# A change to a kernel

A Trainium2 kernel in raw Bass. Each change is traced through the code before it is run; then its result is given, and at the end why.

## The inputs

From the reference program:

~~~python
kernel_name = 'mk_seq_preln_d1_jaxref_r8_32d78f'
~~~

The reference program's inputs, by name, type and shape:

~~~text
L0_attn_inputs: float32 [8, 512, 128]
L0_attn_ln1_g: float32 [128]
L0_attn_ln1_b: float32 [128]
L0_attn_Wq: float32 [128, 16, 8]
L0_attn_Wk: float32 [128, 16, 8]
L0_attn_Wv: float32 [128, 16, 8]
L0_attn_Whq: float32 [16, 8, 32]
L0_attn_Whk: float32 [16, 8, 32]
L0_attn_Wo: float32 [16, 8, 128]
L0_attn_ln2_g: float32 [128]
L0_attn_ln2_b: float32 [128]
L0_attn_W1: float32 [128, 512]
L0_attn_b1: float32 [512]
L0_attn_W2: float32 [512, 128]
L0_attn_b2: float32 [128]
L0_ffn_wqkv: float32 [2, 128, 1536]
L0_ffn_q_scale: float32 [2, 64]
L0_ffn_k_scale: float32 [2, 64]
L0_ffn_wo: float32 [2, 512, 128]
L0_ffn_ln_g: float32 [2, 128]
L0_ffn_ln_b: float32 [2, 128]
L0_ffn_w1: float32 [2, 128, 682]
L0_ffn_b1: float32 [2, 682]
L0_ffn_w2: float32 [2, 341, 128]
L0_ffn_b2: float32 [2, 128]
~~~

## The kernel

This version passes the check below. Parts that the changes do not touch are left out, as marked.

~~~python
from contextlib import ExitStack
import numpy as np
import concourse.bass as bass
from concourse import mybir
ALU = mybir.AluOpType
ACT = mybir.ActivationFunctionType
AX = mybir.AxisListType
F32 = mybir.dt.float32
F16 = mybir.dt.float16
BF16 = mybir.dt.bfloat16
P = 128
B, S, D = 8, 512, 128
DEPTH = 2
TPB = S // P
NT = B * TPB
H, DH, NB = 16, 8, 32
MLP = 512
SHIFT = 64.0
UNITS = 8
SLOTS = 4 * UNITS
LEAD_SCORES = 1
LEAD_MAX = 12
LEAD_PREP = 49
TILE_SLOTS = 8
# ... lines 25 to 33 stand in the diff
def in_range(x, count):
    return x if 0 <= x < count else None
def every(n, period, count):
    return n // period if n % period == 0 and 0 <= n // period < count else None
def streams(n):
    return {
        "scores": in_range(n + LEAD_SCORES, B * SLOTS),
        "max": in_range(n + LEAD_MAX, B * SLOTS),
        "exp": in_range(n, B * SLOTS),
        "pv": every(n - 2, 2, B * 16),
        "out": every(n - UNITS, UNITS, B * 4),
        "heads_out": every(n - UNITS - 2, UNITS, B * 4),
        "shift": every(n + 3, UNITS, B * 4),
        "att_t": every(n - SLOTS - 6, SLOTS, B),
        "proj": every(n - SLOTS - 8, SLOTS, B),
        "stats": every(n - SLOTS - 9, SLOTS, B),
    }
def tile_at_step(n, step):
    return every(n + LEAD_PREP - step, TILE_SLOTS, NT)
def bench_uses(n):
    early, late = [], []
    for uses, step, x in ((early, "qkv", tile_at_step(n, 2)),
                          (early, "clk", tile_at_step(n, 4)),
                          (early, "clq", tile_at_step(n, 6)),
                          (early, "proj", every(n - SLOTS - 7, SLOTS, B)),
                          (late, "heads_out", every(n - UNITS - 1, UNITS, B * 4)),
                          (late, "shift", every(n + 4, UNITS, B * 4)),
                          (late, "att_t", every(n - SLOTS - 5, SLOTS, B)),
                          (late, "xn", tile_at_step(n, -8))):
        if x is not None:
            uses.append((step, x))
    return early, late
STACK_PARTS = ((1, 0), (0, 0), (1, 1), (0, 1))
BENCH_BANKS = 3
BENCH_ORDER, BENCH_BANK, BENCH_BEFORE, BENCH_LAST = {}, {}, {}, {}
# ... lines 69 to 75 stand in the diff
def over_slots(slot):
    for n in range(FIRST_SLOT, LAST_SLOT):
        slot(n)
def before(use):
    return BENCH_BEFORE[use]
def bank_of(use):
    return BENCH_BANK[use]
def build(nc, a, debug=None):
    with ExitStack() as ctx:
        a["semaphores"] = ctx
        def sb(name, shape, dt=F32, c=ctx):
            return c.enter_context(nc.sbuf_tensor(name, shape, dt))
        X = sb("X", [P, NT, D])
        Z = sb("Z", [P, NT, D])
        R1 = sb("R1", [P, NT])
        stats = sb("stats", [P, NT, 6])
        XT = sb("XT", [P, B, S])
        mlp_w = mlp_weights(nc, a, ctx)
        layer_w = early_layer_weights(nc, a, ctx)
        clustered_attention(nc, a, X, Z, XT, R1, stats, mlp_w, layer_w["early_loads"])
        late_layer_weights(nc, a, ctx, layer_w)
        layer_w["ident"] = mlp_w["ident"]
        local_layers(nc, a, X, XT, Z[:].rearrange("p (b t) d -> p b (t d)", b=B), layer_w)
def _np_of(dtype):
    return mybir.dt.np(dtype)
def layouts(inputs):
    i = {k: np.ascontiguousarray(v) for k, v in inputs.items()}
    eye = np.zeros((P, P), np.float32)
    eye[np.arange(P), np.arange(P)] = 1
    def hash_blocks(w):
        out = np.zeros((H, DH, H, NB), np.float32)
        for h in range(H):
            out[h, :, h, :] = w[h]
        return out.reshape(P, H * NB)
    a = {
        "x": i["L0_attn_inputs"], "ident": eye, "ident16": eye.astype(np.float16),
        "wq": i["L0_attn_Wq"].reshape(P, P), "wk": i["L0_attn_Wk"].reshape(P, P),
        "wv": i["L0_attn_Wv"].reshape(P, P),
        "wqT": np.ascontiguousarray(i["L0_attn_Wq"].reshape(P, P).T),
        "wkT": np.ascontiguousarray(i["L0_attn_Wk"].reshape(P, P).T),
        "whq": hash_blocks(i["L0_attn_Whq"]), "whk": hash_blocks(i["L0_attn_Whk"]),
        "wo": i["L0_attn_Wo"].reshape(P, P),
        "ln1_g": i["L0_attn_ln1_g"].reshape(P, 1), "ln1_b": i["L0_attn_ln1_b"].reshape(P, 1),
    }
    swap = np.r_[LD // 2:LD, 0:LD // 2]
    gains = np.stack([np.stack([g, g[:, swap]], 1) for g in (i["L0_ffn_q_scale"], i["L0_ffn_k_scale"])], 1)
    def chunks(v):
        out = np.zeros((DEPTH, P, 2, len(HC)), np.float32)
        for side in range(2):
            for n, (c, m) in enumerate(HC):
                out[:, :m, side, n] = v[:, side * HID + c:side * HID + c + m]
        return out.reshape(DEPTH, P, -1)
    a |= {
        "mlp_w1": i["L0_attn_W1"], "mlp_w2": i["L0_attn_W2"],
        "mlp_b1": np.ascontiguousarray(i["L0_attn_b1"].reshape(MLP // P, P).T),
        "ln2_g": i["L0_attn_ln2_g"].reshape(P, 1), "ln2_b": i["L0_attn_ln2_b"].reshape(P, 1),
        "mlp_b2_rows": np.ascontiguousarray(np.broadcast_to(i["L0_attn_b2"], (P, D))),
        "identb": eye.astype(_np_of(BF16)), "band": band_mask().astype(_np_of(BF16)),
        "mean_of": np.full((P, P), 1.0 / D, np.float32),
        "wqkv": i["L0_ffn_wqkv"], "lwo": i["L0_ffn_wo"], "rot": rotary_tables(),
        "gains": np.ascontiguousarray(np.broadcast_to(gains.reshape(DEPTH, 1, -1), (DEPTH, P, 4 * LD))),
        "fw1": i["L0_ffn_w1"], "fb1": chunks(i["L0_ffn_b1"]),
        "fln": np.ascontiguousarray(np.stack([i["L0_ffn_ln_g"], i["L0_ffn_ln_b"]], 2)),
        "fb2": i["L0_ffn_b2"].reshape(DEPTH, P, 1), "fw2": i["L0_ffn_w2"],
    }
    return a
def mlp_weights(nc, a, ctx):
    def sb(name, shape):
        return ctx.enter_context(nc.sbuf_tensor("mlp_" + name, shape, F32))
    w = {"ident": sb("ident", [P, P]), "w1": sb("w1", [P, MLP]), "w2": sb("w2", [P, MLP // P, D]),
         "b1": sb("b1", [P, MLP // P]), "ln2": sb("ln2", [P, 2]), "b2_rows": sb("b2_rows", [P, D])}
    w["loads"] = [(w["ident"][:], a["ident"]), (w["w1"][:], a["mlp_w1"]),
                  (w["w2"][:], a["mlp_w2"].rearrange("(c p) d -> p c d", p=P)), (w["b1"][:], a["mlp_b1"]),
                  (w["ln2"][:, 0:1], a["ln2_g"]), (w["ln2"][:, 1:2], a["ln2_b"]),
                  (w["b2_rows"][:], a["mlp_b2_rows"])]
    return w
def early_layer_weights(nc, a, ctx):
# ... lines 153 to 175 left out
def clustered_attention(nc, a, X, Z, XT, R1, stats, weights, early_loads):
    mlp_loads = weights["loads"]
    with ExitStack() as ctx:
# ... lines 179 to 207 left out
        prob = sb("prob", [P, 4, 4, S])
        heads_raw = sb("heads_raw", [P, S])
        inv_sum = sb("inv_sum", [P, TPB, 4])
        att_tok = sb("att_tok", [P, TPB, H, DH])
        att_T = sb("att_T", [P, S])
        scores_ps = ps("scores_ps", [P, 2, S])
        max_ps = ps("max_ps", [P, 2, S])
        heads_ps = ps("heads_ps", [P, S])
        bench_ps = ps("bench", [P, BENCH_BANKS, S])
        in_stats = sb("in_stats", [P, NT, 6])
        moments = sb("in_moments", [P, NT, 2])
        dev, r0, var1 = sb("in_dev", [P, NT]), sb("in_r0", [P, NT]), sb("in_var1", [P, NT])
        dev1, minus_mean = sb("in_dev1", [P, NT]), sb("in_minus_mean", [P, NT])
        eps = sb("in_eps", [P, 2])
        loads = [(ident[:], a["ident"]), (ident16[:], a["ident16"]),
                 (w_qkv[:, 0, :], a["wq"]), (w_qkv[:, 1, :], a["wk"]), (w_qkv[:, 2, :], a["wv"]),
                 (w_qT[:, 0, :], a["wqT"]), (w_qT[:, 1, :], a["wkT"]),
                 (w_hash[:, 0, :], a["whq"]), (w_hash[:, 1, :], a["whk"]),
                 (w_o[:], a["wo"]), (ln1[:, 0:1], a["ln1_g"]), (ln1[:, 1:2], a["ln1_b"])] + mlp_loads
        loaded = [sem(f"in_loaded{b}") for b in range(B)]
        stats_done, moments_done, eps_set = sem("in_stats_done"), sem("in_moments_done"), sem("in_eps_set")
        dev_done, dev1_done = sem("in_dev_done"), sem("in_dev1_done")
        r0_done, r0_sq_done, var1_done = sem("in_r0_done"), sem("in_r0_sq_done"), sem("in_var1_done")
        r1_done, minus_mean_done = sem("in_r1_done"), sem("in_minus_mean_done")
        first_z_made, z_made = sem("first_z_made"), sem("z_made")
        w_loaded, folded, w_cl_made = sem("w_loaded"), sem("folded"), sem("w_cl_made")
        cleared, constants_set = sem("cleared"), sem("constants_set")
        bench_filled = sem("bench_filled")
        proj_added = sem("proj_added")
        xn_made = sem("xn_made")
        xnT_made = sem("xnT_made")
        qkv_made = sem("qkv_made")
        cl_max_made = [sem(f"cl_max_made{side}") for side in range(2)]
        cl_sub_made = [sem(f"cl_sub_made{side}") for side in range(2)]
        cl_exp_made = [sem(f"cl_exp_made{side}") for side in range(2)]
        cl_half_made = [sem(f"cl_half_made{side}") for side in range(2)]
        cl_quarter_made = [sem(f"cl_quarter_made{side}") for side in range(2)]
        cl_sum_made = [sem(f"cl_sum_made{side}") for side in range(2)]
        cl_inv_made = [sem(f"cl_inv_made{side}") for side in range(2)]
        cl_share_made = [sem(f"cl_share_made{side}") for side in range(2)]
        hi_made = [sem(f"hi_made{side}") for side in range(2)]
        lo_made = [sem(f"lo_made{side}") for side in range(2)]
        v_made = sem("v_made")
        stack_made = {(side, half): sem(f"stack_made_{side}{half}") for side, half in STACK_PARTS}
        max_scored = sem("max_scored")
        max_made = sem("max_made")
        shift_made = sem("shift_made")
        shift_row_made = sem("shift_row_made")
        shift_placed = sem("shift_placed")
        mlp_ident, w1, w2, b1, ln2, b2_rows = (weights[x] for x in ("ident", "w1", "w2", "b1", "ln2", "b2_rows"))
        room = stack[:, 0].rearrange("p s h q -> p (s h q)").bitcast(F32)
        hid = room[:, 0:2 * MC * S].rearrange("p (a c q) -> p a c q", a=2, c=MC)
        y, yT, base, w = (room[:, 2 * MC * S + i * 2 * S:2 * MC * S + (i + 1) * 2 * S].rearrange(
            "p (a q) -> p a q", a=2) for i in range(4))
        y, base, w = (x.rearrange("p a (t d) -> p a t d", t=TPB) for x in (y, base, w))
        mlp_eps, power = sb("mlp_eps", [P, 2, TPB]), sb("mlp_power", [P, TPB])
        in_moments = sb("mlp_in_moments", [P, NT, 2])
        in_var, in_inv, in_shift = (sb("mlp_in_" + x, [P, NT]) for x in ("var", "inv", "shift"))
        out_stats, out_moments = sb("mlp_out_stats", [P, 2, TPB, 6]), sb("mlp_out_moments", [P, 2, TPB, 2])
        out_var, out_inv, out_shift = (sb("mlp_out_" + x, [P, 2, TPB]) for x in ("var", "inv", "shift"))
        early_loaded = sem("early_loaded")
        powers_set, tok_stats_done = sem("powers_set"), sem("tok_stats_done")
        in_moments_done, in_var_done, in_inv_done, in_shift_done = (
            sem("mlp_in_" + x) for x in ("moments", "var", "inv", "shift"))
        y_made, turned, yT_made = sem("mlp_y_made"), sem("mlp_turned"), sem("mlp_yT_made")
        h_filled, h_made = sem("mlp_h_filled"), sem("mlp_h_made")
        o_filled, added = sem("mlp_o_filled"), sem("mlp_added")
        base_half, base_made = sem("mlp_base_half"), sem("mlp_base_made")
        out_stats_done, out_moments_done, out_var_done, out_inv_done, out_shift_done = (
            sem("mlp_out_" + x) for x in ("stats", "moments", "var", "inv", "shift"))
        w_made, out_turned, XT_made = sem("mlp_w_made"), sem("mlp_out_turned"), sem("mlp_XT_made")
        def tiles(buf, b):
            return buf[:, b * TPB:(b + 1) * TPB, :]
        def batch_or_none(b):
            return b if 0 <= b < B else None
        def mlp_at(n):
            return (n - MLP_SLOT) // MLP_STEPS - 1, (n - MLP_SLOT) % MLP_STEPS
        def run(slot):
# ... lines 286 to 294 stand in the diff
        heads_moved = sem("heads_moved")
        inv_made = sem("inv_made")
        att_made = sem("att_made")
        att_T_made = sem("att_T_made")
        block = ctx.enter_context(nc.Block())
        def pairs(ap):
            return ap.rearrange("p (a e) n -> p a e n", e=2)
        def in_stack(side, features, at, width, copies):
            runs = [[width, copies], [1, width]] if copies > 1 else [[1, width]]
            return bass.AP(stack_tok[:].tensor, side * H * P + (96 if features else 0) + at,
                           [[2 * H * P, P], [2 * P, H // 2], [32 if features else P + 32, 2]] + runs)
        def inverse_of(side):
            return cl_inv[:, side, :].unsqueeze(2).to_broadcast([P, H, NB])
        def features_of(x, side):
            return pairs(qkv[:, x % 2, side].rearrange("p (h f) -> p h f", f=DH))
        def share_of(x, side):
            return cl[:, x % 2, side].rearrange("p (h n) -> p h n", n=NB)
        def skipped(side):
            return TPB if side == 0 else 0
        @block.tensor
        def _(pe):
            pe.wait_ge(w_loaded, 16 * len(loads))
            for i in range(2):
                nc.tensor.matmul(max_ps[:, i, :], w_qT[:, i, :], w_hash[:, i, :],
                                 start=True, stop=True).then_inc(folded, 1)
            def bench_is_free(use):
                if before(use) is not None:
                    bench_is_read(before(use))
            def bench_is_read(use):
                step, x = use
                if step == "xn":
                    pe.wait_ge(xnT_made, x + 1)
                elif step == "qkv":
                    pe.wait_ge(qkv_made, x + 1)
                elif step in ("clq", "clk"):
                    pe.wait_ge(cl_sub_made[step == "clk"], x + 1)
                elif step == "heads_out":
                    pe.wait_ge(att_made, x + 1)
                elif step == "att_t":
                    pe.wait_ge(att_T_made, x + 1)
                elif step == "proj":
                    pe.wait_ge(proj_added, x + 1)
                elif step == "shift":
                    pe.wait_ge(shift_row_made, x + 1)
            def make_scores(u):
                par, g, kt, pr = u // SLOTS % 2, u // UNITS % 4, u % UNITS // 2, u % 2
                if u % UNITS == 0:
                    pe.wait_ge(shift_placed, 32 * (u // UNITS + 1))
                if u > 0:
                    pe.wait_ge(exp_made, u)
                for i in range(2):
                    h = 4 * g + 2 * pr + i
                    mm = nc.tensor.matmul(scores_ps[:, i, :], stack[:, par, 1, h, kt * P:(kt + 1) * P],
                                          stack[:, par, 0, h, :], start=True, stop=True)
                mm.then_inc(scored, 1)
            def make_max_scores(u):
                b, g, w = u // SLOTS, u // UNITS % 4, u % UNITS
                pair, qt, last = 2 * g + w % 2, w // 2, b * TPB + TPB - 1
                if g == 0 and w == 0:
                    pe.wait_ge(stack_made[1, 0], 16 * (last + 1))
                    pe.wait_ge(stack_made[0, 0], 16 * last)
                elif g == 0 and qt == 3:
                    pe.wait_ge(stack_made[0, 0], 16 * (last + 1))
                elif g == 2 and w == 0:
                    pe.wait_ge(stack_made[1, 1], 16 * (last + 1))
                    pe.wait_ge(stack_made[0, 1], 16 * (last + 1))
                if u > 0:
                    pe.wait_ge(max_made, u)
                for e in range(2):
                    rows = slice(FEATURES[e], FEATURES[e] + 3 * DH)
                    mm = nc.tensor.matmul(max_ps[:, e, :], stack[rows, b % 2, 0, 2 * pair + e, qt * P:(qt + 1) * P],
                                          stack[rows, b % 2, 1, 2 * pair + e, :], start=True, stop=True)
                mm.then_inc(max_scored, 1)
            def weight_values(c):
                par, g, kt = c // 16 % 2, c // 4 % 4, c % 4
                pe.wait_ge(exp_made, 2 * c + 2)
                if kt == 0:
                    if c // 4 > 0:
                        pe.wait_ge(heads_moved, c // 4)
                    if g == 0:
                        pe.wait_ge(v_made, TPB * (c // 16 + 1))
                for j in range(4):
                    mm = nc.tensor.matmul(heads_ps[32 * j:32 * j + 32, :],
                                          v_pad[:, par, kt, 4 * g + j, :],
                                          prob[:, c % 4, j, :],
                                          start=(kt == 0), stop=(kt == 3))
                mm.then_inc(pv_made, 1)
            def fill_bench(use):
                bench = bench_ps[:, bank_of(use), :]
                bench16 = bench.bitcast(F16)
                bench_is_free(use)
                step, x = use
                if step == "xn":
                    pe.wait_ge(xn_made, x + 1)
                    mm = nc.tensor.transpose(bench[:, 0:P], xn[:, x % 2, :], ident[:])
                elif step == "qkv":
                    pe.wait_ge(xnT_made, x + 1)
                    if x == 0:
                        pe.wait_ge(w_cl_made, 1)
                    mm = nc.tensor.matmul(bench[:, 0:3 * D], xnT[:, x % 2, :],
                                          w_qkv[:].rearrange("p a b -> p (a b)"), start=True, stop=True)
                elif step in ("clq", "clk"):
                    if x == 0:
                        pe.wait_ge(w_cl_made, 1)
                    mm = nc.tensor.matmul(bench, xnT[:, x % 2, :], w_cl[:, step == "clk", :],
                                          start=True, stop=True)
                elif step == "heads_out":
                    pe.wait_ge(heads_moved, x + 1)
                    for qt in range(TPB):
                        mm = nc.tensor.transpose(bench[:, qt * P:(qt + 1) * P],
                                                 heads_raw[:, qt * P:(qt + 1) * P], ident[:])
                elif step == "att_t":
                    pe.wait_ge(att_made, 4 * (x + 1))
                    for qt in range(TPB):
                        mm = nc.tensor.transpose(bench[:, qt * P:(qt + 1) * P],
                                                 att_tok[:, qt].rearrange("p h f -> p (h f)"), ident[:])
                elif step == "proj":
                    pe.wait_ge(att_T_made, x + 1)
                    for qt in range(TPB):
                        mm = nc.tensor.matmul(bench[:, qt * D:(qt + 1) * D],
                                              att_T[:, qt * P:(qt + 1) * P], w_o[:],
                                              start=True, stop=True)
                elif step == "shift":
                    pe.wait_ge(shift_made, x + 1)
                    for qt in range(TPB):
                        mm = nc.tensor.transpose(bench16[0:4, qt * P:(qt + 1) * P],
                                                 shift_tok[:, qt], ident16[:])
                mm.then_inc(bench_filled, 1)
            def slot(n):
                s, (early, late) = streams(n), bench_uses(n)
                if s["max"] is not None:
                    make_max_scores(s["max"])
                for use in early:
                    fill_bench(use)
                if s["pv"] is not None:
                    weight_values(s["pv"])
                if s["scores"] is not None:
                    make_scores(s["scores"])
                for use in late:
                    fill_bench(use)
            def turn_input(b):
# ... lines 436 to 442 stand in the diff
                for i in range(TPB):
                    mm = nc.tensor.transpose(bench_ps[:, 2, i * P:(i + 1) * P], y[:, b % 2, i, :], mlp_ident[:])
# ... lines 445 to 457 stand in the diff
                nc.tensor.matmul(h_bank(b, c), w1[:, c * P:(c + 1) * P], yT[:, b % 2, :],
# ... lines 459 to 470 stand in the diff
                    for c in range(MC):
                        mm = nc.tensor.matmul(o_bank(b)[:, i * D:(i + 1) * D],
                                              hid[:, b % 2, c, i * P:(i + 1) * P], w2[:, c, :],
                                              start=(c == 0), stop=(c == MC - 1))
                mm.then_inc(o_filled, 1)
# ... lines 476 to 482 stand in the diff
                    mm = nc.tensor.transpose(bench_ps[:, 1, i * P:(i + 1) * P], w[:, b % 2, i, :], mlp_ident[:])
                mm.then_inc(out_turned, 1)
            def mlp_slot(n):
                m, k = mlp_at(n)
                if k == 0 and batch_or_none(m + 1) is not None:
                    turn_input(m + 1)
                if k == 0 and batch_or_none(m - 3) is not None:
                    turn_output(m - 3)
                if 1 <= k <= MC and batch_or_none(m) is not None:
                    first_product(m, k - 1)
                if k > MC and batch_or_none(m - 1) is not None:
                    second_product(m - 1, k - MC - 1)
            def both(n):
                if n < LAST_SLOT:
                    slot(n)
                mlp_slot(n)
            run(both)
        @block.vector
        def _(dve):
            nc.vector.memset(eps[:, 0:1], 1e-5)
            nc.vector.memset(eps[:, 1:2], 1e-6).then_inc(eps_set, 1)
            for b in range(B):
                dve.wait_ge(loaded[b], 16)
                for t in range(b * TPB, (b + 1) * TPB):
                    nc.vector.bn_stats(in_stats[:, t, :], X[:, t, :]).then_inc(stats_done, 1)
                    if t:
                        dve.wait_ge(stats_done, t)
                        nc.vector.bn_aggr(moments[:, t - 1, :], in_stats[:, t - 1, :])
            dve.wait_ge(stats_done, NT)
            nc.vector.bn_aggr(moments[:, NT - 1, :], in_stats[:, NT - 1, :]).then_inc(moments_done, 1)
            dve.wait_ge(moments_done, 1)
            dve.wait_ge(dev_done, 1)
            nc.vector.reciprocal(r0[:], dev[:]).then_inc(r0_done, 1)
            dve.wait_ge(r0_done, 1)
            nc.vector.tensor_tensor(var1[:], r0[:], r0[:], ALU.mult).then_inc(r0_sq_done, 1)
            dve.wait_ge(r0_sq_done, 1)
            nc.vector.tensor_tensor(var1[:], var1[:], moments[:, :, 1], ALU.mult).then_inc(var1_done, 1)
            nc.vector.scalar_tensor_tensor(out=minus_mean[:], in0=moments[:, :, 0], scalar=-1.0, in1=r0[:],
                                           op0=ALU.mult, op1=ALU.mult).then_inc(minus_mean_done, 1)
            for t in range(TPB):
                ins = nc.vector.tensor_scalar(Z[:, t, :], X[:, t, :], moments[:, t, 0:1], r0[:, t:t + 1],
                                              ALU.subtract, ALU.mult)
            ins.then_inc(first_z_made, 1)
            dve.wait_ge(dev1_done, 1)
            nc.vector.reciprocal(R1[:], dev1[:]).then_inc(r1_done, 1)
            def filled(step, x):
                dve.wait_ge(bench_filled, BENCH_ORDER[(step, x)] + 1)
                return bench_ps[:, bank_of((step, x)), :]
            def cluster_max(x, side):
                scores = filled(("clq", "clk")[side], x).rearrange("p (h n) -> p h n", n=NB)
                nc.vector.tensor_reduce(cl_max[:, x % 2, side, :], scores, AX.X,
                                        ALU.max).then_inc(cl_max_made[side], 1)
            def cluster_subtract(x, side):
                scores = filled(("clq", "clk")[side], x).rearrange("p (h n) -> p h n", n=NB)
                dve.wait_ge(cl_max_made[side], x + 1)
                if x >= 2:
                    dve.wait_ge(lo_made[side], x - 1)
                nc.vector.tensor_tensor(
                    cl[:, x % 2, side].rearrange("p (h n) -> p h n", n=NB), scores,
                    cl_max[:, x % 2, side, :].unsqueeze(2).to_broadcast([P, H, NB]),
                    ALU.subtract).then_inc(cl_sub_made[side], 1)
            def invert_sum(x, side):
                dve.wait_ge(cl_sum_made[side], x + 1)
                if x >= 1:
                    dve.wait_ge(cl_share_made[side], x)
                nc.vector.reciprocal(cl_inv[:, side, :], cl_sum[:, side, :]).then_inc(cl_inv_made[side], 1)
            def cluster_sum(x, side):
                dve.wait_ge(cl_quarter_made[side], x + 1 - skipped(side))
                nc.vector.tensor_reduce(cl_sum[:, side, :], cl_quarter[:, side], AX.X,
                                        ALU.add).then_inc(cl_sum_made[side], 1)
                invert_sum(x, side)
            def whole_query_chain(x):
                share = share_of(x, 0)
                dve.wait_ge(cl_exp_made[0], x + 1)
                nc.vector.tensor_reduce(cl_sum[:, 0, :], cl[:, x % 2, 0].rearrange("p (h n) -> p h n", n=NB), AX.X,
                                        ALU.add).then_inc(cl_sum_made[0], 1)
                invert_sum(x, 0)
                dve.wait_ge(cl_inv_made[0], x + 1)
                nc.vector.tensor_tensor(share, share, inverse_of(0), ALU.mult).then_inc(cl_share_made[0], 1)
                if x >= 1:
                    dve.wait_ge(stack_made[0, 0], 16 * x)
                    dve.wait_ge(stack_made[0, 1], 16 * x)
                else:
                    dve.wait_ge(constants_set, 1)
                feat = features_of(x, 0)
                dve.wait_ge(qkv_made, x + 1)
                for copy in range(2):
                    nc.vector.tensor_copy(in_stack(0, 1, copy * DH, DH, 1), feat)
                dve.wait_ge(cl_share_made[0], x + 1)
                for copy in range(2):
                    ins = nc.vector.tensor_copy(in_stack(0, 0, copy * NB, NB, 1), pairs(share))
                ins.then_inc(hi_made[0], 1)
                dve.wait_ge(hi_made[0], x + 1)
                nc.vector.tensor_tensor(in_stack(0, 1, 2 * DH, DH, 1), feat, in_stack(0, 1, DH, DH, 1), ALU.subtract)
                nc.vector.tensor_tensor(in_stack(0, 0, 2 * NB, NB, 1), pairs(share), in_stack(0, 0, NB, NB, 1),
                                        ALU.subtract).then_inc(lo_made[0], 1)
            def heads_out(x):
                v = filled("heads_out", x).rearrange("p (q j f) -> p q j f", q=TPB, j=4)
                nc.vector.reciprocal(inv_sum[:], v[:, :, :, DH]).then_inc(inv_made, 1)
                dve.wait_ge(inv_made, x + 1)
                if x % 4 == 0 and x // 4 > 0:
                    dve.wait_ge(att_T_made, x // 4)
                nc.vector.tensor_tensor(att_tok[:, :, 4 * (x % 4):4 * (x % 4) + 4, :],
                                        v[:, :, :, 0:DH],
                                        inv_sum[:].unsqueeze(3).to_broadcast([P, TPB, 4, DH]),
                                        ALU.mult).then_inc(att_made, 1)
            def add_projection(x):
                zz = Z[:, x * TPB:(x + 1) * TPB, :]
                nc.vector.tensor_tensor(zz, filled("proj", x).rearrange("p (t d) -> p t d", d=D), zz,
                                        ALU.add).then_inc(proj_added, 1)
            def token_stats(x):
                dve.wait_ge(proj_added, x + 1)
                for t in range(x * TPB, (x + 1) * TPB):
                    nc.vector.bn_stats(stats[:, t, :], Z[:, t, :]).then_inc(tok_stats_done, 1)
                dve.wait_ge(tok_stats_done, (x + 1) * TPB)
                for t in range(x * TPB, (x + 1) * TPB):
                    nc.vector.bn_aggr(in_moments[:, t, :], stats[:, t, :]).then_inc(in_moments_done, 1)
            def input_shift(b):
                at = slice(b * TPB, (b + 1) * TPB)
                dve.wait_ge(in_inv_done, b + 1)
                nc.vector.scalar_tensor_tensor(out=in_shift[:, at], in0=in_moments[:, at, 0], scalar=-1.0,
                                               in1=in_inv[:, at], op0=ALU.mult, op1=ALU.mult
                                               ).then_inc(in_shift_done, 1)
            def add_second(b):
                par = b % 2
                dve.wait_ge(o_filled, 2 * (b + 1))
                dve.wait_ge(base_made, b + 1)
                nc.vector.tensor_tensor(tiles(X, b), o_bank(b).rearrange("p (t d) -> p t d", d=D),
                                        base[:, par], ALU.add).then_inc(added, 1)
                dve.wait_ge(added, b + 1)
                for i in range(TPB):
                    nc.vector.bn_stats(out_stats[:, par, i], X[:, b * TPB + i, :]).then_inc(out_stats_done, 1)
                dve.wait_ge(out_stats_done, (b + 1) * TPB)
                if b - 1 > 0:
                    dve.wait_ge(out_var_done, b - 1)
                for i in range(TPB):
                    nc.vector.bn_aggr(out_moments[:, par, i], out_stats[:, par, i]).then_inc(out_moments_done, 1)
            def output_shift(b):
                par = b % 2
                dve.wait_ge(out_inv_done, b + 1)
                if b - 1 > 0:
                    dve.wait_ge(w_made, b - 1)
                nc.vector.scalar_tensor_tensor(out=out_shift[:, par], in0=out_moments[:, par, :, 0], scalar=-1.0,
                                               in1=out_inv[:, par], op0=ALU.mult, op1=ALU.mult
# ... lines 627 to 635 stand in the diff
                    add_second(m - 1)
            def row_maxima(u):
                w, grp = u % UNITS, u // UNITS
                dve.wait_ge(max_scored, u + 1)
                nc.vector.tensor_reduce(row_max[:, grp % 2, w // 2, :, w % 2], max_ps[:], AX.X,
                                        ALU.max).then_inc(max_made, 1)
            def slot(n):
                s = streams(n)
                for step, task, side in ((5, cluster_max, 1), (6, cluster_subtract, 1), (7, cluster_max, 0),
                                         (8, cluster_subtract, 0), (9, cluster_sum, 1), (11, cluster_sum, 0)):
                    x = tile_at_step(n, step)
                    if x is not None and task == cluster_sum and side == 0 and x < TPB:
                        whole_query_chain(x)
                    elif x is not None:
                        task(x, side)
                if s["heads_out"] is not None:
                    heads_out(s["heads_out"])
                if s["proj"] is not None:
                    add_projection(s["proj"])
                if s["stats"] is not None:
                    token_stats(s["stats"])
                if s["max"] is not None:
                    row_maxima(s["max"])
            def both(n):
                if n < LAST_SLOT:
                    slot(n)
                mlp_slot(n)
            run(both)
        @block.scalar
        def _(act):
            act.wait_ge(eps_set, 1)
            act.wait_ge(moments_done, 1)
            nc.scalar.activation(dev[:], moments[:, :, 1], ACT.Sqrt, bias=eps[:, 0:1]).then_inc(dev_done, 1)
            act.wait_ge(w_loaded, 16 * len(loads))
            nc.scalar.activation(w_qkv[:, 0, :], w_qkv[:, 0, :], ACT.Copy, scale=LOGIT_SCALE * float(DH) ** -0.5)
            act.wait_ge(var1_done, 1)
            nc.scalar.activation(dev1[:], var1[:], ACT.Sqrt, bias=eps[:, 1:2]).then_inc(dev1_done, 1)
            act.wait_ge(folded, 2)
            for i in range(2):
                ins = nc.scalar.activation(w_cl[:, i, :], max_ps[:, i, :], ACT.Copy)
            ins.then_inc(w_cl_made, 1)
            act.wait_ge(minus_mean_done, 1)
            def standardise(t):
                nc.scalar.activation(Z[:, t, :], X[:, t, :], ACT.Identity, bias=minus_mean[:, t:t + 1],
                                     scale=r0[:, t:t + 1]).then_inc(z_made, 1)
            def filled(step, x):
                act.wait_ge(bench_filled, BENCH_ORDER[(step, x)] + 1)
                return bench_ps[:, bank_of((step, x)), :]
            def exponentiate(u):
                c, pr = u // 2, u % 2
                act.wait_ge(scored, u + 1)
                if c >= 4:
                    act.wait_ge(pv_made, c - 3)
                nc.scalar.activation(prob[:, c % 4, 2 * pr:2 * pr + 2, :], scores_ps[:],
                                     ACT.Exp, scale=1.0 / LOGIT_SCALE).then_inc(exp_made, 1)
            def turn_input(x):
                nc.scalar.activation(xnT[:, x % 2, :], filled("xn", x)[:, 0:P], ACT.Identity,
                                     bias=ln1[:, 1:2], scale=ln1[:, 0:1]).then_inc(xnT_made, 1)
            def take_qkv(x):
                bench = filled("qkv", x)
                if x >= 2:
                    act.wait_ge(v_made, x - 1)
                    act.wait_ge(lo_made[0], x - 1)
                    act.wait_ge(lo_made[1], x - 1)
                nc.scalar.activation(qkv[:, x % 2].rearrange("p a b -> p (a b)"), bench[:, 0:3 * D],
                                     ACT.Copy).then_inc(qkv_made, 1)
            def shift_tokens(grp):
                act.wait_ge(max_made, UNITS * (grp + 1))
                if grp > 0:
                    act.wait_ge(shift_row_made, grp)
                nc.scalar.activation(shift_tok[:], row_max[:, grp % 2].rearrange("p q e j -> p q (e j)"), ACT.Copy,
                                     scale=1.0 / SHIFT).then_inc(shift_made, 1)
            def shift_rows(x):
                bench = filled("shift", x)
                if x > 0:
                    act.wait_ge(shift_placed, 32 * x)
                nc.scalar.activation(shift_row[:], bench.bitcast(F16)[0:4, 0:S], ACT.Copy).then_inc(shift_row_made, 1)
# ... lines 713 to 716 left out
            def slot(n):
# ... lines 718 to 727 left out
                if s["out"] is not None:
# ... lines 729 to 732 left out
                    nc.scalar.activation(heads_raw[:], heads_ps[:], ACT.Copy).then_inc(heads_moved, 1)
# ... lines 734 to 741 left out
            def centre(b):
                act.wait_ge(in_shift_done, b + 1)
                if b == 0:
                    act.wait_ge(scored, (B - 1) * SLOTS)
                elif b - 1 > 0:
# ... lines 747 to 752 left out
            def take_yT(b):
                act.wait_ge(turned, b + 1)
                if b - 1 > 0:
                    act.wait_ge(h_filled, MC * (b - 1))
                nc.scalar.activation(yT[:, b % 2, :], bench_ps[:, 2, :], ACT.Identity, bias=ln2[:, 1:2],
                                     scale=ln2[:, 0:1]).then_inc(yT_made, 1)
            def hidden(b, c):
                act.wait_ge(h_filled, MC * b + c + 1)
                if b - 1 > 0:
                    act.wait_ge(o_filled, 2 * (b - 1))
                nc.scalar.activation(hid[:, b % 2, c, :], h_bank(b, c), ACT.Relu,
                                     bias=b1[:, c:c + 1]).then_inc(h_made, 1)
# ... lines 765 to 772 left out
            def take_turned(b):
# ... lines 774 to 776 left out
                nc.scalar.activation(XT[:, b, :], bench_ps[:, 1, :], ACT.Copy).then_inc(XT_made, 1)
            def mlp_slot(n):
                m, k = mlp_at(n)
                if k == 1 and batch_or_none(m + 1) is not None:
                    take_yT(m + 1)
                if 2 <= k < 2 + MC and batch_or_none(m) is not None:
                    hidden(m, k - 2)
                if k == MC and batch_or_none(m - 3) is not None:
                    take_turned(m - 3)
                if k == MLP_STEPS - 1 and batch_or_none(m + 2) is not None:
                    centre(m + 2)
                if k == MLP_STEPS - 1 and batch_or_none(m - 2) is not None:
# ... lines 789 to 795 left out
        def _(pool):
# ... lines 797 to 870 left out
            def add_base(b):
                if b == 0:
                    pool.wait_ge(scored, (B - 1) * SLOTS)
                elif b - 1 > 0:
                    pool.wait_ge(added, b - 1)
# ... lines 876 to 890 left out
            def mlp_slot(n):
                m, k = mlp_at(n)
                b = every(n - SLOTS - 10, SLOTS, B)
                if b is not None:
                    invert_input(b)
                if k == 2 and batch_or_none(m - 1) is not None:
                    add_base(m - 1)
                if k == MLP_STEPS - 1 and batch_or_none(m - 1) is not None:
# ... lines 899 to 905 left out
        def _(sp):
# ... lines 907 to 919 left out
            def turn_stack(x, side, half):
                b, t = x // TPB, x % TPB
                sp.wait_ge(lo_made[side], x + 1)
                if t == 0 and b >= 2:
                    sp.wait_ge(scored, SLOTS * (b - 2) + 16 * (half + 1))
# ... lines 925 to 952 left out
def local_layers(nc, a, X, XT, C, weights):
    tag = "la_"
    with ExitStack() as ctx:
# ... lines 956 to 1004 left out
        h_made = sem("h_made")
# ... lines 1006 to 1136 left out
        def _(pe):
# ... lines 1138 to 1154 left out
            def project(T, use):
                b, t = T // TPB, T % TPB
                if t == 0 and use == PROJ_Q:
                    pe.wait_ge(h_made, 2 * (b + 1))
# ... lines 1159 to 1240 left out
            def gated(f, i):
# ... lines 1242 to 1245 left out
                if f % B == 0:
# ... lines 1247 to 1249 left out
                    elif i == 1:
# ... lines 1251 to 1628 left out
        def _(pool):
# ... lines 1630 to 1662 left out
            def shift_tokens(b):
# ... lines 1664 to 1668 left out
                nc.gpsimd.tensor_copy(hT[0:64, b % 2, :], x[0:64, :]).then_inc(h_made, 1)
                pool.wait_ge(h_made, 2 * b + 1)
                nc.gpsimd.tensor_copy(hT[64:P, b % 2, 1:S], x[64:P, 0:S - 1]).then_inc(h_made, 1)
                pool.wait_ge(h_made, 2 * (b + 1))
# ... lines 1673 to 1721 left out
~~~

## The check

Each version is built for the chip and then run in the instruction-level simulator with its race detector on. The run must end, and the outputs must be finite and agree with the reference within bounds. A version can fail by a data race, a semaphore race, a deadlock, NaN or inf, wrong values, a read of memory that it has not written, or a refusal by the build. The simulator fills memory that was never written with NaN and refuses most reads of bytes that still belong to an earlier tile.

## Change 1, to the kernel above

~~~diff
--- before.py
+++ after.py
@@ -25,9 +25,9 @@
 FIRST_STEP, LAST_STEP = -10, 18
 FIRST_SLOT = FIRST_STEP - LEAD_PREP
 LAST_SLOT = B * SLOTS + 16
-MLP_SLOT = B * SLOTS - 17
+MLP_SLOT = B * SLOTS - 30
 MLP_STEPS = 7
-TWO_BANKS = MLP_SLOT - 3
+ONE_BANK = MLP_SLOT - 3
 MC = MLP // P
 LOGIT_SCALE = 10.0
 FEATURES = (96, 0)
@@ -69,7 +69,7 @@
 for _n in range(FIRST_SLOT, LAST_SLOT):
     for _u in (*bench_uses(_n)[0], *bench_uses(_n)[1]):
         BENCH_ORDER[_u] = len(BENCH_ORDER)
-        _banks = BENCH_BANKS if _n < TWO_BANKS else BENCH_BANKS - 1
+        _banks = BENCH_BANKS if _n < ONE_BANK else 1
         BENCH_BANK[_u] = BENCH_ORDER[_u] % _banks
         BENCH_BEFORE[_u] = BENCH_LAST.get(BENCH_BANK[_u])
         BENCH_LAST[BENCH_BANK[_u]] = _u
@@ -286,9 +286,11 @@
             for n in range(FIRST_SLOT, MLP_SLOT + MLP_STEPS * (B + 4)):
                 slot(n)
         def h_bank(b, c):
-            return max_ps[:, c % 2, :] if b < 3 or c < 2 else scores_ps[:, c % 2, :]
+            if b < 2:
+                return bench_ps[:, 1, :]
+            return max_ps[:, c % 2, :] if b == 2 or c < 2 else scores_ps[:, c % 2, :]
         def o_bank(b):
-            return bench_ps[:, 2, :] if b < 2 else bench_ps[:, 0, :] if b % 2 == 0 else heads_ps[:]
+            return bench_ps[:, 2, :] if b < 4 else heads_ps[:] if b % 2 == 0 else bench_ps[:, 0, :]
         scored = sem("scored")
         exp_made = sem("exp_made")
         pv_made = sem("pv_made")
@@ -436,7 +438,7 @@
                 pe.wait_ge(y_made, b + 1)
                 if b == 0:
                     bench_is_read(BENCH_LAST[2])
-                elif b in (3, 4):
+                elif 3 <= b < 7:
                     pe.wait_ge(added, b - 2)
                 else:
                     pe.wait_ge(yT_made, b)
@@ -445,13 +447,15 @@
                 mm.then_inc(turned, 1)
             def first_product(b, c):
                 pe.wait_ge(yT_made, b + 1)
-                if b == 0 and c < 2:
+                if b == 0 and c == 0:
+                    bench_is_read(BENCH_LAST[1])
+                elif b < 2:
+                    pe.wait_ge(h_made, MC * b + c)
+                elif b == 2 and c < 2:
                     pe.wait_ge(max_made, B * SLOTS)
-                elif b < 3:
-                    pe.wait_ge(h_made, MC * b + c - 1)
                 elif b == 3 and c >= 2:
                     pe.wait_ge(exp_made, B * SLOTS)
-                elif b == 3:
+                elif b < 4:
                     pe.wait_ge(h_made, MC * b + c - 1)
                 else:
                     pe.wait_ge(h_made, MC * (b - 1) + c + 1)
@@ -459,12 +463,12 @@
                                  start=True, stop=True).then_inc(h_filled, 1)
             def second_product(b, half):
                 pe.wait_ge(h_made, MC * (b + 1))
-                if b < 2:
+                if b < 4:
                     pe.wait_ge(yT_made, b + 3)
-                elif b == 2:
+                elif b == 4:
+                    pe.wait_ge(heads_moved, B * 4)
+                elif b == 5:
                     bench_is_read(BENCH_LAST[0])
-                elif b == 3:
-                    pe.wait_ge(heads_moved, B * 4)
                 else:
                     pe.wait_ge(added, b - 1)
                 for i in (2 * half, 2 * half + 1):
@@ -476,7 +480,7 @@
             def turn_output(b):
                 pe.wait_ge(w_made, b + 1)
                 if b == 0:
-                    bench_is_read(BENCH_LAST[1])
+                    pe.wait_ge(h_made, 2 * MC)
                 else:
                     pe.wait_ge(XT_made, b)
                 for i in range(TPB):
@@ -627,9 +631,8 @@
                                                ).then_inc(out_shift_done, 1)
             def mlp_slot(n):
                 m, k = mlp_at(n)
-                b = every(n - SLOTS - 11, SLOTS, B)
-                if b is not None:
-                    input_shift(b)
+                if k == 1 and batch_or_none(m + 2) is not None:
+                    input_shift(m + 2)
                 if k == 1 and batch_or_none(m - 2) is not None:
                     output_shift(m - 2)
                 if k == MLP_STEPS - 1 and batch_or_none(m - 1) is not None:
~~~

### Trace

1. The hunks, in order.
- Constants: `MLP_SLOT` goes from 239 to 226, and `ONE_BANK` is 223 where `TWO_BANKS` was 236.
- Bench map: uses at slots from 223 on all take bench bank 0.
- `h_bank`: batches 0 and 1 move to bench bank 1; batch 2 uses `max_ps`; later batches use `max_ps` for c < 2 and `scores_ps` otherwise.
- `o_bank`: batches 0 to 3 use bench bank 2, 4 and 6 use `heads_ps`, 5 and 7 use bench bank 0.
- `turn_input`: the `added` wait now covers b = 3..6.
- `first_product` and `second_product`: waits rewritten for the new banks.
- `turn_output(0)`: waits `h_made` 8 in place of the bench reader.
- Vector `mlp_slot`: `input_shift` moves from slot 32b+43 to k == 1 with b = m+2.

2. Calendar. B*SLOTS is 256 and LAST_SLOT is 272. With `m = (n-226)//7 - 1`, m = -2 covers slots 219–225, m = -1 covers 226–232, m = 0 covers 233–239, m = 1 covers 240–246, m = 2 covers 247–253, m = 3 covers 254–260, m = 5 covers 268–274. The run ends before 226 + 84 = 310, beyond LAST_SLOT, so no slot is cut off.

3. Bench map. There are 208 uses in all. Those from slot 223 on are heads_out 27..31 (225, 233, 241, 249, 257), shift 29..31 (228, 236, 244), att_t 6 and 7 (229, 261), and proj 6 and 7 (231, 263). That is 12 uses, orders 196..207, all in bank 0. Order 195 is shift 28 (slot 220) in bank 0, 194 is heads_out 26 (217) in bank 2, 193 is shift 27 (212) in bank 1. So `BENCH_LAST[2]` is heads_out 26, `BENCH_LAST[1]` is shift 27 and `BENCH_LAST[0]` is proj 7. No attention use touches banks 1 or 2 after those.

4. Does a single bank starve the tensor queue? Each fill waits for the previous reader. heads_out 27 waits `shift_row_made` 29, fed by shift 28. att_t 6 at 229 waits for shift 29's reader; `shift` in `streams` puts that at 229, and it needs the tensor fill of 228 (the scalar call itself is left out). proj 6 at 231 waits `att_T_made` 7, stream slot 230. heads_out 28 at 233 waits `proj_added` 7, vector slot 232, where `add_projection` stands ahead of `row_maxima`. shift 30 at 236 follows the vector's heads_out at 234. The last pair, att_t 7 and proj 7, follows at 261 and 263. Every reader stands at or before the slot that waits for it, and no reader needs a later fill, so there is no cycle here.

5. Is the stack's parity 0 free thirteen slots earlier? `room` is `stack[:, 0]`, 32 KiB: 4096 fp32 for `hid` and 4096 for y, yT, base and w. Batch 6 reads it through score unit 223, issued at slot 222. `centre(0)`, now at slot 225, has `act.wait_ge(scored, (B - 1) * SLOTS)`, which is 224. `add_base(0)` has the same wait. Batch 6's max products come earlier in the tensor queue, and the Trainium skill (TensorE page) states that MATMULs start and complete in program order, so `scored` 224 covers them. Batch 7 is parity 1.

6. Moved `input_shift`. For b = 0 it runs at slot 220, b = 1 at 227, b = 6 at 262, b = 7 at 269. Its wait `in_inv_done, b + 1` comes from the pool's `invert_input` at 32b+42: slot 42, 74, 234, 266. The statistics for b = 7 are issued at 265. The consumer `centre(b)` stands at k == 6 of the same m: 225, 232, 267, 274. Could centre wait for a shift issued behind it? The shift at k = 1 precedes it each time, and `in_shift_done` still counts up by batch. Operands and bytes are unchanged; only the position is new.

7. Bench bank 2, shared by input transposes and second products. `turn_input(0)` at 226 waits `att_made` 27. `turn_input(1)` at 233 waits `yT_made` 1, and `turn_input(2)` at 240 waits `yT_made` 2. `second_product(0)` at 245–246 waits `yT_made` 3, so transpose 2 has been read; that read is at 241. `turn_input(3)` at 247 waits `added` 1, set by `add_second(0)` at vector 246. The alternation continues: product 1 waits yT 4, input 4 waits added 2, product 3 waits yT 6, input 6 at 268 waits added 4. Input 7 takes the `else`, `yT_made` 7, since product 4 no longer uses bank 2. Both directions are closed.

8. Bench bank 1. First product (0,0) at 234 waits `shift_row_made` 28. Then `h_made, MC * b + c`: (0,1) waits 1, (0,3) waits 3, (1,0) waits 4, (1,3) waits 7. That demands the immediately preceding read, right for one bank. Does it lock? Tensor slot 235 waits for `hidden(0,0)` in scalar slot 235; that slot's exponent needs `scored` 236, issued by tensor slot 234. It does not. `turn_output(0)` at 254 waits `h_made` 8, the last read of batch 1; later ones wait `XT_made`.

9. `max_ps` and `scores_ps`. (2,0) at 248 and (2,1) wait `max_made` 256; the last maxima are at vector 243. (2,2) waits 9 and (2,3) waits 10, the reads of (2,0) and (2,1). (3,0) waits 4*3-1 = 11, the read of (2,2); (3,1) waits 12, the read of (2,3). (3,2) at 257 waits `exp_made` 256, given by the exponent at slot 255. (4,c) waits 12+c+1, the read of (3,c), which sits in the same bank. The new `elif b < 4` catches exactly b = 2 with c ≥ 2 and b = 3 with c < 2. All banks line up.

10. `o_bank` late. Product 4 at 273 goes to `heads_ps` after `heads_moved` 32, the out step of slot 256. Product 5 at 280 goes to bank 0 after `proj_added` 8. Product 6 waits `added` 5, the read of product 4 in `heads_ps`; product 7 waits `added` 6, the read of product 5 in bank 0. `add_second` uses the same `o_bank`, so reader and writer agree.

11. Double buffers. `hidden` waits `o_filled` 2*(b-1) and `take_yT` waits `h_filled` 4*(b-1); both depend on batch counts alone. The rest of `centre` and of the pool's steps is left out, but the relative MLP phases of `centre`, `add_base` and `invert_output` do not move. Whether a left-out line still names `TWO_BANKS` cannot be seen; its two printed uses are both replaced.

12. Weighing. Every new bank handover found a wait whose count matches its last reader, and no wait points at later work on its own chain. The riskiest new access is `second_product(b)` writing bench bank 2 between transposes; `pe.wait_ge(yT_made, b + 3)` and, in return, `pe.wait_ge(added, b - 2)` close it. The forecast is a pass, with the remaining doubt in left-out lines.

Verdict before the run: it passes the check (chance of passing: 88 in 100).

### Result

The version passed the check. It also gave the right result on a Trainium2 chip.

## Why change 1 passed

A near version deadlocked:

~~~text
DeadlockException: Deadlock detected!
simulate(): machine quiescent with 33 timeline(s) still parked — deadlock:
  core 0 I-3044: parked on SemWait { wait: SyncWait { sync_type: semaphore, id: 173, ant_name: Some("mlp_added"), wait_mode: sem_ge_imm, wait_value: Some(1), wait_reg: None }, receive_overhead_ns: 29 }
  core 0 I-5091: parked on SemWait { wait: SyncWait { sync_type: semaphore, id: 155, ant_name: Some("max_scored"), wait_mode: sem_ge_imm, wait_value: Some(254), wait_reg: None }, receive_overhead_ns: 7 }
[cut]
~~~

From that version to this one:

~~~diff
--- before.py
+++ after.py
@@ -439,6 +439,6 @@
                 if b == 0:
                     bench_is_read(BENCH_LAST[2])
-                elif 2 <= b < 6:
-                    pe.wait_ge(added, b - 1)
+                elif 3 <= b < 7:
+                    pe.wait_ge(added, b - 2)
                 else:
                     pe.wait_ge(yT_made, b)
@@ -465,5 +465,5 @@
                 pe.wait_ge(h_made, MC * (b + 1))
                 if b < 4:
-                    pe.wait_ge(yT_made, b + 2)
+                    pe.wait_ge(yT_made, b + 3)
                 elif b == 4:
                     pe.wait_ge(heads_moved, B * 4)
~~~

The sharing of bench bank 2 could most easily have broken. `o_bank` sends products 0 to 3 to the bank that `turn_input` fills, so the two must alternate in the tensor queue's order. That queue issues `turn_input(2)` at slot 240, `second_product(0)` at 245 and 246, and `turn_input(3)` at 247.

Here `turn_input(2)` takes `pe.wait_ge(yT_made, b)`. Product 0 waits for `yT_made` 3, the read of input 2 issued at slot 241. `turn_input(3)` waits for `added` 1, which `add_second(0)` sets at vector slot 246. Each wait therefore looks back.

The near version had `elif 2 <= b < 6` with `pe.wait_ge(added, b - 1)`. `turn_input(2)` then needed `added` 1, which depends on `second_product(0)`, five slots later in the same queue. The message shows a wait for `mlp_added` 1, likely this one. Its other wait, `max_scored` 254, fits exactly: slot 240 issues max unit 252 before `mlp_slot(240)`, and unit 253 belongs to slot 241.

The rule, from the code and the message, is that an in-order queue must not wait for a result of its own later instruction. `yT_made, b + 3` makes the product wait for the read of the extra transpose, which the queue already issues before it.

The trace in hindsight. The forecast was right. Step 7 decided it: it placed input 2 at 240, product 0 at 245–246, `add_second(0)` at 246 and input 3 at 247, and matched the waits both ways. Steps 8 to 10 close the other bank handovers with correct counts.

Step 11 left open whether an unseen line still names `TWO_BANKS`; the passing run shows that nothing executed failed on it. Its claim about the rest of `centre` and the pool's steps rested on left-out lines, as did the scalar shift call in step 4; the result is consistent with both.

To carry over. When a PSUM bank comes to be shared by two stages of a software pipeline, list both stages in the issuing queue's slot order and check that each wait names a read whose producer was issued earlier in that queue, as well as the bank's last reader.
